# A change to a kernel

A Trainium2 kernel in raw Bass. Each change is traced through the code before it is run; then its result is given, and at the end why.

## The inputs

From the reference program:

~~~python
kernel_name = 'mk_prb_d2_jaxref_r8_6b1a92'
~~~

The reference program's inputs, by name, type and shape:

~~~text
L0_attn_hidden_states: float32 [2, 1024, 256]
L0_attn_W_qkvz: float32 [256, 12288]
L0_attn_W_ba: float32 [256, 64]
L0_attn_conv_w: float32 [8192, 4]
L0_attn_dt_bias: float32 [32]
L0_attn_A_log: float32 [32]
L0_attn_norm_w: float32 [128]
L0_attn_W_out: float32 [4096, 256]
L0_ffn_W_r: float32 [8, 256]
L0_ffn_b_r: float32 [8]
L0_ffn_W1: float32 [1024, 256]
L0_ffn_b1: float32 [1024]
L0_ffn_W2: float32 [256, 1024]
L0_ffn_b2: float32 [256]
L0_ffn_A1: float32 [8, 8, 256]
L0_ffn_B1: float32 [8, 1024, 8]
L0_ffn_A2: float32 [8, 8, 1024]
L0_ffn_B2: float32 [8, 256, 8]
L1_attn_Wq: float32 [16, 256]
L1_attn_Wk: float32 [16, 256]
L1_attn_Wog: float32 [256, 256]
L1_attn_Wig: float32 [256, 256]
L1_attn_Wo: float32 [256, 256]
L1_attn_g_norm_w: float32 [256]
L1_ffn_w_gate: float32 [256, 1024]
L1_ffn_w_up: float32 [256, 1024]
L1_ffn_w_down: float32 [1024, 256]
~~~

## The kernel

This version passes the check below. Parts that the changes do not touch are left out, as marked.

~~~python
from contextlib import ExitStack, contextmanager
import concourse.bass as bass
from concourse import mybir
F32 = mybir.dt.float32
U32 = mybir.dt.uint32
ALU = mybir.AluOpType
ACT = mybir.ActivationFunctionType
AX = mybir.AxisListType
P = 128
B, T, D = 2, 1024, 256
KT = D // P
C = T // P
NT = B * C
HK, HV, DK = 16, 32, 128
U = 4
STEPS = HK * C
PAIRS = STEPS // 2
# ... lines 18 to 20 left out
H = P // 2
MAT = H * (H + 1)
LN_EPS = 1e-5
class Step:
    def __init__(self, i, off):
        self.i, self.off = i, off
        self.live = i is not None or 0 <= off < STEPS
# ... lines 28 to 30 left out
    def at(self, scale=1, add=0):
        return self.count(scale * self.off + add, scale * SLOTS)
    def done(self, back=0):
        return self.at(1, 1 - back)
    def part(self, j, back=0):
        return self.at(2, j + 1 - back)
    def pairs(self, scale=1, add=0):
        return self.count(scale * (self.off // 2) + add, scale * SLOTS // 2)
# ... lines 39 to 43 left out
    def back(self, lag):
        return Step(self.i, self.k - lag)
# ... lines 46 to 48 left out
def phase_semaphores(nc):
    held = []
    def new(name):
        held.append(nc.alloc_semaphore(name))
        return held[-1]
    yield new
    nc.clear_and_free_semaphores(held)
    nc.all_engine_barrier()
def masks(nc, ctx):
    sb = lambda n, s, d=F32: ctx.enter_context(nc.sbuf_tensor(n, s, d))
# ... lines 59 to 66 left out
    made = ctx.enter_context(nc.semaphore("masks_made"))
    rows_made = ctx.enter_context(nc.semaphore("rows_made"))
    m["made"] = made
    with nc.Block() as block:
        @block.gpsimd
        def _(pool):
            for k in ("ident", "le", "gt", "ones", "row0", "row1"):
                last = pool.memset(m[k][:], 1.0 if k in ("le", "gt", "ones") else 0.0)
            last.then_inc(made, 1)
            pool.wait_ge(made, 1)
            pool.memset(m["row0"][0:H, :], 1.0).then_inc(rows_made, 1)
            pool.wait_ge(rows_made, 1)
            pool.memset(m["row1"][H:P, :], 1.0).then_inc(rows_made, 1)
# ... lines 80 to 84 left out
            pool.affine_select(out=m["gt"][:], in_=m["gt"][:], compare_op=ALU.is_ge, fill=0.0,
                               base=-1, pattern=[[-1, P]], channel_multiplier=1).then_inc(made, 1)
            pool.wait_ge(made, 2)
    return m
def delta_rule(nc, ins, m, l2, hd, acc, xn, xnT, gates, rows):
    S_P, S_S, S_F, S_L, S_D, S_E = 0, 1, 2, 6, 7, 8
    RING = 8
    with ExitStack() as ctx:
        sb = lambda n, sh, d=F32: ctx.enter_context(nc.sbuf_tensor(n, sh, d))
        ev = ctx.enter_context(phase_semaphores(nc))
# ... lines 95 to 99 left out
        conv = [sb(f"conv{h}", [P, 2, 4, B, H]) for h in range(2)]
        ykq = [sb(f"ykq{r}", [P, 2, 4, B, H]) for r in range(4)]
        yv = sb("yv", [P, 2, 4, B, H])
# ... lines 103 to 106 left out
        le4 = sb("le4", [P, U, H])
        rowb = [sb(f"rowb{r}", [P, U, H]) for r in range(2)]
        ET = sb("ET", [P, U, H])
        ETm = sb("ETm", [P, U, H])
        ETn = sb("ETn", [P, U, H])
        lower = sb("lower", [64, 16, 16])
        N = [sb(f"N{r}", [P, U, H]) for r in range(RING)]
        attn = [sb(f"attn{r}", [P, U, H]) for r in range(RING)]
# ... lines 115 to 121 stand in the diff
        Wb = sb("Wb", [64, 16, 16])
# ... lines 123 to 130 stand in the diff
        oq = [sb(f"oq{r}", [P, U, P]) for r in range(2)]
        zz = [sb(f"zz{r}", [P, B, 256]) for r in range(2)]
        gat = sb("gat", [P, U, P])
        gatn = sb("gatn", [P, U, P])
# ... lines 135 to 144 stand in the diff
        pKU = [bank[6 + b][:, 0:256].rearrange("p (v n) -> p v n", v=2) for b in range(B)]
        pAU = bU[3]
        half = (slice(0, H), slice(H, P))
        nd = nc.dram_tensor("blk_n", (4 * U * MAT,), F32, kind="Internal").ap()
        td = nc.dram_tensor("blk_t", (4 * U * MAT,), F32, kind="Internal").ap()
        wd = nc.dram_tensor("blk_w", (4 * U * MAT,), F32, kind="Internal").ap()
        def part_of(d, h):
# ... lines 152 to 157 stand in the diff
            "setup", "wz_in", "wo_in", "nw_in", "tz_in", "n_out", "blk_in", "t_out", "t_in", "w_out",
            "w_in"))
        (pa_mm, pb_mm, z_mm, kq_tp, v_tp, gram_mm, ks_mm, qs_mm, u_mm, up_mm, au_mm, g_tp, out_mm) = (
# ... lines 161 to 167 stand in the diff
        (acc_rdy, R_rdy, zz_rdy, y_rdy, Us_rdy, N_rdy, S_rdy, o_rdy, gat_rdy, attn_rdy) = (ev(n) for n in (
            "acc_rdy", "R_rdy", "zz_rdy", "y_rdy", "Us_rdy", "N_rdy", "S_rdy", "o_rdy", "gat_rdy", "attn_rdy"))
        tap_a = {k: ev(f"tap{k}a_rdy") for k in (2, 1, 0)}
        tap_b = {k: ev(f"tap{k}b_rdy") for k in (2, 1, 0)}
        (gs_rdy, ET_rdy, halo_rdy, sse_rdy, nrm_rdy, nn_rdy, der_rdy, o1_rdy, o2_rdy, o3_rdy, sc_rdy) = (
            ev(n) for n in ("gs_rdy", "ET_rdy", "halo_rdy", "sse_rdy", "nrm_rdy", "nn_rdy", "der_rdy",
                            "o1_rdy", "o2_rdy", "o3_rdy", "sc_rdy"))
        lower_rdy, ETn_rdy, le4_rdy = ev("lower_rdy"), ev("ETn_rdy"), ev("le4_rdy")
        rowb_in, rel_rdy = [ev(f"rowb{r}_in") for r in range(2)], ev("rel_rdy")
        base_in, tmp_rdy, row_rdy, base_rdy = ev("base_in"), ev("tmp_rdy"), ev("row_rdy"), ev("base_rdy")
        ln_st, ln_mv, ln_ve, ln_rs, ln_xn, ln_tp, ln_out = (ev("ln1_" + n) for n in (
            "st", "mv", "ve", "rs", "xn", "tp", "out"))
        qk_mm, qk_out = ev("ln1_qk_mm"), ev("ln1_qk_out")
# ... lines 181 to 183 left out
        ROWS = 14
# ... lines 185 to 192 left out
        def ends(eng, s, sem, t, back=0):
            if s.i is None:
                wait(eng, sem, min(t.done(back), STEPS))
        def upto(s, val):
            return min(val, STEPS) if s.i is None else val
        def held(eng, val):
            if not isinstance(val, int):
                eng.to_reg(val)
            return val
        def wait(eng, sem, val):
            if not (isinstance(val, int) and val <= 0):
                eng.wait_ge(sem, val)
        def last_chunk(s, back):
            return s.off(back) - (STEPS - C) if s.i is None and s.off(back) >= STEPS - C else None
# ... lines 207 to 210 left out
        with nc.Block() as block:
            @block.sync
            def _(sp):
# ... lines 214 to 219 left out
                for h in range(2):
                    sp.dma_start(part_of(td, h), zeros).then_inc(tz_in, 16)
                    sp.dma_start(part_of(wd, h), zeros).then_inc(tz_in, 16)
                def key_weights(s):
# ... lines 224 to 227 left out
                    sp.wait_ge(m["made"], 2)
# ... lines 229 to 232 left out
                    sp.dma_start(ckq[:, 0:1, :], cw[:, bass.ds(t.head(1, HK), 1), :]).then_inc(wkq_in, 16)
                    sp.dma_start(ckq[:, 1:2, :], cw[:, h, :]).then_inc(wkq_in, 16)
                def gate_weights(s):
# ... lines 236 to 239 left out
                    sp.wait_ge(m["made"], 2)
                    wait(sp, z_mm, free)
                    sp.dma_start(wz[:], wq[:, :, bass.ds(t.head(), 1), 4 * P:6 * P]).then_inc(wz_in, 16)
                def out_weights(s):
# ... lines 244 to 247 left out
                    sp.wait_ge(m["made"], 2)
                    wait(sp, out_mm, free)
                    sp.dma_start(wout[:], wo[:, bass.ds(t.head(2), 2), :]).then_inc(wo_in, 16)
                def decays(s):
# ... lines 252 to 255 left out
                    sp.wait_ge(m["made"], 2)
                    sp.wait_ge(hd["rows_out"], 64)
                    wait(sp, exp_rdy, free)
                    for b in range(B):
                        sp.dma_start(rowb[t.c % 2][half[b]].rearrange("p (s v) n -> p s (v n)", s=2),
                                     rows[t.c, b, :, bass.ds(t.head(), 1), :].rearrange("s h n -> s (h n)").partition_broadcast(H)
                                     ).then_inc(rowb_in[t.c % 2], 16)
                def value_weights(s):
                    t = s.back(S_P - 1)
                    if not t.live or t.c != 1 or (t.i is None and t.off < C):
                        return
                    free = held(sp, t.at(1, -1))
                    sp.wait_ge(m["made"], 2)
                    wait(sp, y_rdy, free)
                    h = bass.ds(t.head(), 1)
                    sp.dma_start(wv[:], wq[:, :, h, 2 * P:4 * P]).then_inc(wv_in, 16)
                    sp.dma_start(cv[:], cw[:, bass.ds(t.head(2, 2 * HK), 2), :]).then_inc(wv_in, 16)
                def base_out(s):
# ... lines 274 to 281 stand in the diff
                    wait(sp, t_in, before)
                    sp.wait_ge(tz_in, 64)
# ... lines 284 to 290 stand in the diff
                    wait(sp, x16_mm, solved)
                    for b in range(B):
                        sp.dma_start(Tp[r][half[b]].rearrange("p c u n -> p (c u) n"),
                                     matrices(td, 0, 2 * U, b)).then_inc(t_in, 16)
                    sp.wait_ge(m["made"], 2)
# ... lines 296 to 303 stand in the diff
                        return
                    made, read = held(sp, t.done()), held(sp, t.pairs(16))
                    sp.wait_ge(m["made"], 2)
                    wait(sp, N_rdy, made)
                    wait(sp, blk_in, read)
                    for b in range(B):
                        sp.dma_start(matrices(nd, U * (t.c % 2), U, b), N[t.c % RING][half[b]]).then_inc(n_out, 16)
                def base_load(s):
# ... lines 312 to 314 left out
                    sent, free = held(sp, t.at(32, 32)), held(sp, t.pairs())
                    sp.wait_ge(m["made"], 2)
                    wait(sp, n_out, sent)
                    wait(sp, base_rdy, free)
                    sp.dma_start(Bk[:], blocks(nd)).then_inc(blk_in, 16)
                def body(s):
                    base_load(s)
                    decays(s)
                    key_weights(s)
                    value_weights(s)
                    gate_weights(s)
                    out_weights(s)
                    base_out(s)
# ... lines 328 to 334 stand in the diff
                pool.memset(mhalf[:], -0.5)
                pool.memset(mkX[:], -1.0)
                pool.wait_ge(m["made"], 2)
                for u in range(U):
                    last = pool.tensor_copy(le4[half[0], u, :], m["le"][half[0], half[0]])
                last.then_inc(le4_rdy, 1)
                pool.wait_ge(le4_rdy, 1)
                for u in range(U):
                    last = pool.tensor_copy(le4[half[1], u, :], m["le"][half[1], half[1]])
# ... lines 344 to 356 left out
                def step_gates(s):
# ... lines 358 to 360 left out
                    pool.wait_ge(m["made"], 2)
                    wait(pool, S_rdy, t.part(1, 16))
                    pool.tensor_copy(gs[t.c][:].rearrange("p k u -> p (k u)"),
                                     gflat[:, bass.ds(t.at(NKIND * U), NKIND * U)]).then_inc(gs_rdy, 1)
                def derive(s):
# ... lines 366 to 369 left out
                    made, free = held(pool, t.done()), held(pool, t.done(8))
                    pool.wait_ge(m["made"], 2)
                    pool.wait_ge(ssq_rdy, made)
                    wait(pool, gatn_rdy, free)
                    pool.tensor_scalar(y[:, SSE, :], y[:, SSQ, :], 4e-6, None, ALU.add).then_inc(sse_rdy, 1)
# ... lines 375 to 380 left out
                    pool.tensor_tensor(y[:, CC, :].rearrange("p (b v) -> p b v", b=B),
                                       gs[t.c][:, BETA, :].rearrange("p (b v) -> p b v", b=B),
                                       y[:, NN, 0:2].unsqueeze(2).broadcast_to([P, B, 2]), ALU.mult).then_inc(der_rdy, 1)
                def causal(s):
# ... lines 385 to 388 left out
                    wait(pool, attn_rdy, t.done(1))
# ... lines 390 to 399 left out
                def halo(s):
# ... lines 401 to 405 left out
                    pool.wait_ge(m["made"], 2)
# ... lines 407 to 410 left out
                    else:
                        pool.tensor_copy(h[:, :, 0, :, 0:3], h[:, :, 3, :, H:H + 3]).then_inc(halo_rdy, 1)
                def out_scale(s):
# ... lines 414 to 421 left out
                    pool.wait_ge(m["made"], 2)
                    pool.wait_ge(o1_rdy, t.done())
                    pool.tensor_scalar(y[:, O2, :], y[:, O1, :], 1.0 / DK, 16e-6 * DK, ALU.mult,
                                       ALU.add).then_inc(o2_rdy, 1)
# ... lines 426 to 429 left out
                def base_start(t):
                    read, sent, begun, ones = (held(pool, v) for v in (
                        t.pairs(16, 16), t.pairs(16), t.pairs(2, 1), t.pairs(2, 2)))
                    pool.wait_ge(m["made"], 2)
                    pool.wait_ge(blk_in, read)
                    wait(pool, t_out, sent)
                    wait(pool, w_out, sent)
                    pool.tensor_tensor(Tb[:], Bk[:].rearrange("p j i -> p i j"), lower[:], ALU.mult).then_inc(base_in, 1)
                    pool.wait_ge(m["made"], 2)
# ... lines 439 to 441 left out
                def base_row(t, j):
                    tmp = btmp[:, 0:(15 - j) * j].rearrange("p (i c) -> p i c", c=j)
                    if j > 1:
                        pool.wait_ge(row_rdy, t.pairs(ROWS, j - 1))
# ... lines 446 to 448 left out
                    pool.wait_ge(tmp_rdy, t.pairs(ROWS, j))
# ... lines 450 to 469 left out
                def base_last(s):
# ... lines 471 to 475 left out
                    pool.wait_ge(m["made"], 2)
                    pool.wait_ge(row_rdy, t.pairs(ROWS, ROWS))
                    pool.tensor_copy(Wb[:], Tb[:].rearrange("p i c -> p c i")).then_inc(base_rdy, 1)
                def norm_scale(s):
# ... lines 480 to 484 left out
                    pool.tensor_scalar(lrs[:, two], lmv[:, two, 1], LN_EPS, None, ALU.add).then_inc(ln_ve, 1)
# ... lines 486 to 501 left out
            def _(pe):
# ... lines 503 to 512 left out
                def queries(s, h):
# ... lines 514 to 517 left out
                    for b in range(B):
                        i = pe.matmul(bank[7][half[b], 256:512], kq_of(t)[:, 1, quarter(t, h), b, :],
                                      S[:, 2 * b:2 * b + 2, :].rearrange("p v n -> p (v n)"), start=True, stop=True)
                    i.then_inc(qs_mm, 1)
                def x16(s):
                    t = s.back(S_L)
                    if not t.live:
                        return
                    T, Nt = Tp[t.c // 2 % 2][:, t.c % 2], N[t.c % RING]
                    loaded, before = held(pe, t.pairs(32, 32)), held(pe, t.done(1))
# ... lines 528 to 549 stand in the diff
                    if not t.live:
                        return
# ... lines 552 to 560 stand in the diff
                    if not t.live:
                        return
# ... lines 563 to 571 stand in the diff
                    if not t.live:
                        return
                    y = kq_of(t)
                    wait(pe, y_rdy, t.pairs(2, 1))
                    wait(pe, kd_rdy, t.done(1))
                    wait(pe, attn_rdy, t.done(1))
                    wait(pe, gT_rdy, t.done(S_E + 1 - S_F))
                    for j in range(2):
                        for h in range(2):
                            i = pe.transpose(bU[2][:, 2 * j + h], y[:, j, quarter(t, h)].rearrange("p b n -> p (b n)"), m["ident"][:])
                    i.then_inc(kq_tp, 1)
                def causal(s):
# ... lines 584 to 587 left out
                    wait(pe, attn_rdy, t.done(1))
# ... lines 589 to 595 left out
                def values(s):
# ... lines 597 to 599 left out
                    wait(pe, y_rdy, t.pairs(2, 2))
# ... lines 601 to 606 left out
                def project(s, j):
# ... lines 608 to 615 left out
                    if j:
                        wait(pe, acc_rdy, t.done(S_E + 1))
                        ends(pe, s, vb_rdy, t, S_F + 1)
                        ends(pe, s, braw_rdy, t, 1)
                    else:
                        wait(pe, zz_rdy, upto(s, t.done(S_L + 1)))
# ... lines 622 to 628 left out
                def zproj(s, h):
# ... lines 630 to 632 left out
                    if h == 0:
                        pe.wait_ge(wz_in, t.head(16, 16))
                        wait(pe, araw_rdy, upto(s, t.done(-S_L)))
# ... lines 636 to 642 left out
                def solve(s, h):
# ... lines 644 to 646 left out
                    ready, solved = held(pe, t.part(h)), held(pe, t.done())
                    pe.wait_ge(m["made"], 2)
                    wait(pe, R_rdy, ready)
                    wait(pe, w3_rdy, solved)
# ... lines 651 to 665 left out
                def attend(s, h):
# ... lines 667 to 669 left out
                    solved, made, read = held(pe, t.part(h)), held(pe, t.done()), held(pe, t.done(1))
                    pe.wait_ge(m["made"], 2)
                    wait(pe, Us_rdy, solved)
                    wait(pe, attn_rdy, made)
# ... lines 674 to 679 left out
                def gated_tp(s):
# ... lines 681 to 684 left out
                    wait(pe, kd_rdy, upto(s, t.done(S_F - S_E)))
                    wait(pe, attn_rdy, upto(s, t.done(S_F - S_E)))
# ... lines 687 to 692 left out
                def project_out(s):
# ... lines 694 to 698 left out
                    wait(pe, vb_rdy, upto(s, t.done(S_F - S_E)))
# ... lines 700 to 704 left out
                def norm_tp(s):
                    c = last_chunk(s, S_E + 3)
                    if c is None or c >= C:
                        return
                    pe.wait_ge(ln_xn, c + 1)
                    pe.wait_ge(kd_rdy, STEPS)
                    pe.wait_ge(gT_rdy, min(STEPS - C + c + 4, STEPS))
                    if c:
                        pe.wait_ge(ln_out, c)
                    for k in range(KT):
                        for h in range(2):
                            i = pe.transpose(bU[2][:, 2 * k + h], xn[:, 2 * c + h, k * P:(k + 1) * P], m["ident"][:])
                    i.then_inc(ln_tp, 1)
                def low_rank(s):
                    c = last_chunk(s, S_E + 4)
# ... lines 720 to 726 stand in the diff
                        n = 2 * c + h
                        for k in range(KT):
                            i = pe.matmul(bank[5][:, 32 * h:32 * h + 32], xnT[:, k, n * P:(n + 1) * P], l2["wqkT"][:, k, :],
                                          start=(k == 0), stop=(k == KT - 1))
                    i.then_inc(qk_mm, 1)
                def body(s):
                    keys(s, 0)
# ... lines 734 to 759 left out
            def _(act):
                act.wait_ge(setup, 4)
                act.wait_ge(nw_in, 16)
                def silu(s):
# ... lines 764 to 768 left out
                    if t.c % 2:
                        wait(act, v_tp, t.at(1, -1))
                    else:
                        wait(act, qs_mm, t.at(2, -12))
# ... lines 773 to 776 left out
                def ztanh(s):
# ... lines 778 to 782 left out
                    act.activation(zz[t.c % 2][:], bB[1], ACT.Tanh, scale=0.5).then_inc(zt_rdy, 1)
# ... lines 784 to 801 left out
                def clamp(s):
# ... lines 803 to 805 left out
                    act.wait_ge(rowb_in[t.c % 2], t.pairs(32, 32))
# ... lines 807 to 882 left out
                def low_rank_ev(s):
# ... lines 884 to 887 left out
                    act.activation(l2["qk"][:, 2 * c:2 * c + 2, :].rearrange("p n d -> p (n d)"), bank[5][:, 0:64],
                                   ACT.Copy).then_inc(qk_out, 1)
# ... lines 890 to 908 left out
            def _(dve):
# ... lines 910 to 914 left out
                def accumulate(s):
# ... lines 916 to 920 left out
                    dve.tensor_tensor(a, a, bank[0][:], ALU.add).then_inc(acc_rdy, 1)
                def norm_stats(s):
# ... lines 923 to 925 left out
                    dve.wait_ge(acc_rdy, STEPS - C + c + 1)
# ... lines 927 to 942 left out
                def rhs(s, h):
# ... lines 944 to 949 left out
                    for v in range(2):
                        u = 2 * h + v
                        i = dve.scalar_tensor_tensor(out=R[:, u, :], in0=pKS[:, v], scalar=gs[t.c][:, NGAM, u:u + 1],
                                                     in1=vb[t.c % RING][:, u, :], op0=ALU.mult, op1=ALU.add)
                    i.then_inc(R_rdy, 1)
                def gate(s):
# ... lines 956 to 958 left out
                    dve.wait_ge(zt_rdy, t.done())
                    z = zz[t.c % 2]
                    dve.scalar_tensor_tensor(out=z[:], in0=z[:], scalar=1.0, in1=bB[1], op0=ALU.add,
                                             op1=ALU.mult).then_inc(zz_rdy, 1)
                def xev16(s):
                    t = s.back(S_L)
                    if not t.live:
# ... lines 966 to 992 stand in the diff
                        return
                    y = (yv if t.c % 2 else kq_of(t))[:].rearrange("p j c b n -> p (j c b n)")
                    dve.wait_ge(tanh_rdy, t.done())
                    dve.scalar_tensor_tensor(out=y, in0=y, scalar=1.0,
                                             in1=conv[t.c % 2][:].rearrange("p j c b n -> p (j c b n)"), op0=ALU.add,
                                             op1=ALU.mult).then_inc(y_rdy, 1)
                def uscale(s, h):
# ... lines 1000 to 1005 left out
                    dve.tensor_tensor(Us[:, two], pU, ty[t.c][:, CC, two].unsqueeze(2).broadcast_to([P, 2, P]),
                                      ALU.mult).then_inc(Us_rdy, 1)
                def strict(s):
# ... lines 1009 to 1013 left out
                    wait(dve, x16_mm, t.done(RING))
                    wait(dve, n_out, t.at(32, 32 - 32 * RING))
                    split = lambda a: a.rearrange("p (s v) n -> p s v n", s=2)
                    dve.tensor_tensor(split(N[t.c % RING][:]), split(ETn[:]),
                                      pGram[:, :, 0, :].unsqueeze(2).broadcast_to([P, 2, 2, H]), ALU.mult).then_inc(N_rdy, 1)
                def attention(s):
# ... lines 1020 to 1026 left out
                    dve.tensor_tensor(split(attn[t.c % RING][:]), split(ETm[:]),
                                      pGram[:, :, 1, :].unsqueeze(2).broadcast_to([P, 2, 2, H]), ALU.mult).then_inc(attn_rdy, 1)
# ... lines 1029 to 1039 left out
                def output(s):
# ... lines 1041 to 1046 left out
                    dve.tensor_tensor(gat[:], oq[t.c % 2][:], pAU, ALU.add).then_inc(o_rdy, 1)
# ... lines 1048 to 1051 left out
                def tap(s, j, ks):
# ... lines 1053 to 1058 left out
                    for k in ks:
                        if k < 2:
                            dve.wait_ge(done[k + 1], t.done())
                        y = conv[h][:, j].rearrange("p c b n -> p (c b) n")
                        dve.scalar_tensor_tensor(out=y, in0=raw[h][:, j, :, :, k:k + H].rearrange("p c b n -> p (c b) n"),
                                                 scalar=cw[:, j, k:k + 1], in1=y, op0=ALU.mult,
                                                 op1=ALU.add).then_inc(done[k], 1)
                def body(s):
# ... lines 1067 to 1072 stand in the diff
                    output(s)
                    update(s, 0)
                    silu(s)
                    tap(s, 0, (2,))
                    rhs(s, 1)
                    strict(s)
                    add_w2(s)
                    uscale(s, 1)
# ... lines 1081 to 1089 left out
ER, FT = E8 * RK, FFN // P
GA = ER + E8
def routed_tiles(nc, ctx):
    sb = lambda n, sh, d=F32: ctx.enter_context(nc.sbuf_tensor(n, sh, d))
# ... lines 1094 to 1100 left out
def front(nc, ins, m, l2, r, hd, x, xn, xnT):
# ... lines 1102 to 1104 left out
    with ExitStack() as ctx:
        tmp = lambda n, sh, d=F32: ctx.enter_context(nc.sbuf_tensor(n, sh, d))
        sem = ctx.enter_context(phase_semaphores(nc))
# ... lines 1108 to 1127 left out
        half = tmp("ln_half", [P, NT])
# ... lines 1129 to 1149 left out
        with nc.Block() as block:
# ... lines 1151 to 1183 left out
            def _(pool):
                sb_, leb, gtb, midb = sameb, l2["leb"], l2["gtb"], l2["midb"]
                pool.iota(ii[:], pattern=[[1, E8]], base=0, channel_multiplier=0)
                pool.memset(half[:], -0.5).then_inc(pool_rdy, 1)
# ... lines 1188 to 1202 left out
                pool.tensor_scalar(rstd[:], mv[:, :, 1], LN_EPS, None, ALU.add).then_inc(ve_rdy, 1)
                pool.wait_ge(ve_rdy, 1)
                pool.tensor_tensor(rstd[:], rstd[:], half[:], ALU.pow).then_inc(rstd_rdy, 1)
# ... lines 1206 to 1217 left out
            def _(pe):
                def bank(g):
# ... lines 1220 to 1304 left out
            def _(act):
                def bank(g):
# ... lines 1307 to 1348 left out
            def _(v):
                over = lambda t: t.unsqueeze(2).broadcast_to([P, NT, E8])
                rows = lambda t: t[:].unsqueeze(1).broadcast_to([P, NT, E8])
# ... lines 1352 to 1376 left out
                v.tensor_reduce(mx[:], pr[:], AX.X, ALU.add).then_inc(r_dve, 1)
# ... lines 1378 to 1408 left out
                v.tensor_tensor(rd[:], m["ident"][:].unsqueeze(1).broadcast_to([P, NT, P]),
                                rs[:].unsqueeze(2).broadcast_to([P, NT, P]), ALU.mult).then_inc(r_rd, 1)
# ... lines 1411 to 1416 left out
def routed_loop(nc, ins, m, l2, r, hd, x, xn, xnT, gates, rows):
    w1T, w2A, b1c, b2r, b1a, b1d, b2m, topw, wsum, sel, z1T, rb, wba, dtb, alog = (r[k] for k in (
        "w1T", "w2A", "b1c", "b2r", "b1a", "b1d", "b2m", "topw", "wsum", "sel", "z1T", "rb", "wba", "dtb", "alog"))
    with ExitStack() as ctx:
        sb = lambda n, sh, d=F32: ctx.enter_context(nc.sbuf_tensor(n, sh, d))
        sem = ctx.enter_context(phase_semaphores(nc))
# ... lines 1423 to 1451 left out
        with nc.Block() as block:
            @block.tensor
            def _(pe):
# ... lines 1455 to 1486 left out
                def down(n):
                    s, at = n // 4, n % 4 * P
# ... lines 1489 to 1575 left out
            def _(v):
                def start_sum(n):
                    if n >= 2:
                        v.wait_ge(x_rdy, n - 1)
                    v.scalar_tensor_tensor(out=yacc[n % 2][:], in0=b2r[:], scalar=wsum[:, n:n + 1], in1=x[:, n, :],
                                           op0=ALU.mult, op1=ALU.add).then_inc(y_rdy, 1)
                def sums(g):
# ... lines 1583 to 1586 left out
                    v.tensor_tensor(part, part, psB[:, g % 2, :], ALU.add).then_inc(s1_rdy, 1)
                def both(g):
# ... lines 1589 to 1594 left out
                    v.tensor_tensor(part, part, h0[s % 2][:, f, :], ALU.add).then_inc(hb_rdy, 1)
                def masked(n):
# ... lines 1597 to 1600 left out
                    v.tensor_tensor(z2[n % 2][:], psY[:, n % 2, D:D + 2 * ER].rearrange("p (k e r) -> p k e r", e=E8, r=RK),
                                    sel[:, n].unsqueeze(3).broadcast_to([P, 2, E8, RK]), ALU.mult).then_inc(z2_rdy, 1)
# ... lines 1603 to 1607 left out
                def weighted(n):
                    v.wait_ge(y_rdy, n + 1)
                    v.wait_ge(ub_mm, n + 1)
                    v.scalar_tensor_tensor(out=yacc[n % 2][:], in0=psY[:, n % 2, 0:D], scalar=topw[:, n:n + 1],
                                           in1=yacc[n % 2][:], op0=ALU.mult, op1=ALU.add).then_inc(yw_rdy, 1)
                def end_sum(n):
                    v.wait_ge(yw_rdy, n + 1)
                    v.wait_ge(y_mm, n + 1)
                    v.tensor_tensor(x[:, n, :], yacc[n % 2][:], psZ[:, P:P + D], ALU.add).then_inc(x_rdy, 1)
                def gate_sum():
# ... lines 1618 to 1620 left out
                    v.tensor_tensor(xa[:], bav[:, :, :, 2:4],
                                    dtb[:].rearrange("p (a h q) -> p a h q", a=1, q=2).broadcast_to([P, NT, HK, 2]),
                                    ALU.add).then_inc(dve_rdy, 1)
                def gate_log():
                    v.wait_ge(act_rdy, 4)
                    v.scalar_tensor_tensor(out=l1[:], in0=xa[:].rearrange("p n h q -> p (n h q)"), scalar=0.0, in1=l1[:],
                                           op0=ALU.max, op1=ALU.add).then_inc(gate_self, 1)
# ... lines 1628 to 1632 left out
                def gate_out():
                    gf = gth[:].rearrange("p n h q -> p (n h q)")
                    v.tensor_scalar(gf, gf, 1.0, 0.5, ALU.add, ALU.mult).then_inc(gate_self, 1)
# ... lines 1636 to 1639 left out
                def gate_end():
# ... lines 1641 to 1645 left out
                    v.memset(steps[:, :, C - 1, DEC:GLAST1 + 1, 2:4], 0.0).then_inc(gate_self, 1)
# ... lines 1647 to 1670 left out
def second_layer(nc, ins, m, l2, x, xn, xnT, out):
    DQ, H2 = 16, 64
    F, FT = 1024, 8
    with ExitStack() as ctx:
        sb = lambda n, sh, d=F32: ctx.enter_context(nc.sbuf_tensor(n, sh, d))
        sem = ctx.enter_context(phase_semaphores(nc))
        wg = sb("wg", [P, KT, F])
        wu = sb("wu", [P, KT, F])
        wd = sb("wd", [P, FT, D])
# ... lines 1680 to 1683 left out
        with ExitStack() as c2:
            tmp = lambda n, sh: c2.enter_context(nc.sbuf_tensor(n, sh, F32))
# ... lines 1686 to 1694 left out
            pe_s, act_s, dve_s, pk_zero = (c2.enter_context(nc.semaphore("ag_" + n)) for n in ("pe", "act", "dve", "zero"))
            with nc.Block() as block:
                @block.sync
                def _(sp):
                    sp.dma_start(wg[:], ins["L1_ffn_w_gate"].rearrange("(k p) f -> p k f", p=P)).then_inc(wide_in, 16)
                    sp.dma_start(wu[:], ins["L1_ffn_w_up"].rearrange("(k p) f -> p k f", p=P)).then_inc(wide_in, 16)
                    sp.dma_start(wd[:], ins["L1_ffn_w_down"].rearrange("(t p) d -> p t d", p=P)).then_inc(wide_in, 16)
# ... lines 1702 to 1732 left out
                def _(v):
# ... lines 1734 to 1739 left out
                    v.tensor_reduce(sm[:], q[:], AX.X, ALU.add).then_inc(dve_s, 1)
# ... lines 1741 to 1745 left out
                    v.tensor_scalar(kf, kf, 1.0, 0.5, ALU.add, ALU.mult).then_inc(dve_s, 1)
# ... lines 1747 to 1762 left out
        at = sb("at", [P, P])
        S = sb("a_S", [2 * DQ, D])
# ... lines 1765 to 1787 left out
        bU, bH, bY, bT, bA, bO = (ctx.enter_context(nc.psum_tensor("t_" + i, [P, 512], F32)) for i in (
# ... lines 1789 to 1796 left out
        a_rdy, c_rdy, w_rdy, w2_rdy, w3_rdy, k_rdy, hs_rdy = (sem("sp_" + n) for n in (
# ... lines 1798 to 1802 left out
        def wait(eng, s, val):
            if val > 0:
                eng.wait_ge(s, val)
        with nc.Block() as block:
# ... lines 1807 to 1826 left out
            def _(pe):
# ... lines 1828 to 1854 left out
                def attend(n):
# ... lines 1856 to 1858 left out
                    pe.matmul(bO[:, 0:D], at[:], xn[:, n, :], start=False, stop=True).then_inc(o_mm, 1)
# ... lines 1860 to 1921 left out
            def _(s):
# ... lines 1923 to 1952 left out
                def size(n, i):
                    s.wait_ge(h_rdy[i], n + 1)
                    wait(s, c_rdy, n)
                    half = slice(i * 512, (i + 1) * 512)
                    s.activation(a[:, half], h[n % 2][:, half], ACT.Abs).then_inc(a_rdy, 1)
# ... lines 1958 to 1981 left out
            def _(v):
                a4 = a[:].rearrange("p (g j) -> p g j", j=4)
                v.wait_ge(init, 1)
                def accumulate(n):
                    v.wait_ge(y_mm, n + 1)
                    v.scalar_tensor_tensor(out=x[:, n, :], in0=bY[:, 0:D], scalar=0.5, in1=x[:, n, :], op0=ALU.mult,
                                           op1=ALU.add).then_inc(x_rdy, 1)
                def mean(n):
                    v.wait_ge(ss_rdy, n + 1)
                    wait(v, rs_rdy, n)
                    v.tensor_scalar(s1[:], ss[n % 2][:], 1.0 / D, LN_EPS, ALU.mult, ALU.add).then_inc(s1_rdy, 1)
# ... lines 1993 to 2005 left out
                def hidden(n, i):
# ... lines 2007 to 2014 left out
                    v.tensor_tensor(h[n % 2][:, i * 512:(i + 1) * 512], hg[:, i, :], bU[:], ALU.mult).then_inc(h_rdy[i], 1)
                def causal(n):
                    v.wait_ge(a_mm, n + 1)
                    wait(v, o_mm, n)
                    v.tensor_tensor(at[:], bA[:, 0:P], leb[:], ALU.mult).then_inc(at_rdy, 1)
                def state(n):
                    v.wait_ge(s_mm, n + 1)
                    wait(v, s_rdy, n)
                    v.scalar_tensor_tensor(out=S[:], in0=S[:], scalar=GL[:, n:n + 1], in1=bA[0:2 * DQ, 0:D],
                                           op0=ALU.mult, op1=ALU.add).then_inc(s_rdy, 1)
                def sparsify(n):
                    v.wait_ge(a_rdy, 2 * n + 2)
                    wait(v, w3_rdy, n)
# ... lines 2028 to 2035 left out
                    v.tensor_tensor(wins[:, :, 2:4], wins[:, :, 2:4], d2[:], ALU.subtract).then_inc(w2_rdy, 1)
                    v.wait_ge(w2_rdy, n + 1)
                    v.tensor_tensor(wins[:, :, 0:1], wins[:, :, 0:1], d3[:], ALU.add)
                    v.tensor_tensor(wins[:, :, 3:4], wins[:, :, 3:4], d3[:], ALU.subtract).then_inc(w3_rdy, 1)
                    v.wait_ge(w3_rdy, n + 1)
# ... lines 2041 to 2059 left out
def build(nc, ins, out):
    with ExitStack() as ctx:
        sb = lambda n, sh, d=F32: ctx.enter_context(nc.sbuf_tensor(n, sh, d))
# ... lines 2063 to 2075 left out
        with ExitStack() as c2:
            gates = c2.enter_context(nc.sbuf_tensor("gates", [P, STEPS, NKIND, U], F32))
            rows = nc.dram_tensor("decay_rows", (C, B, 2, HK, P), F32, kind="Internal").ap()
# ... lines 2079 to 2133 left out
~~~

## The check

Each version is built for the chip and then run in the instruction-level simulator with its race detector on. The run must end, and the outputs must be finite and agree with the reference within bounds. A version can fail by a data race, a semaphore race, a deadlock, NaN or inf, wrong values, a read of memory that it has not written, or a refusal by the build. The simulator fills memory that was never written with NaN and refuses most reads of bytes that still belong to an earlier tile.

## Change 1, to the kernel above

~~~diff
--- before.py
+++ after.py
@@ -115,7 +115,8 @@
         kd = [sb(f"kd{r}", [P, U, P]) for r in range(RING)]
         vb = [xn[:, 2 * r:2 * r + 2, :].rearrange("p n (v d) -> p (n v) d", v=2) for r in range(RING)]
         Tp = [sb(f"Tp{r}", [P, 2, U, 64]) for r in range(2)]
-        Wp = [sb(f"Wp{r}", [P, 2, U, 64]) for r in range(2)]
+        Wp = [sb(f"Wp{r}", [P, 3, 2, 2, 64]) for r in range(2)]
+        TURNED, W_V0, W_V1 = range(3)
         Wf = [sb(f"Wf{r}", [P, U, H]) for r in range(2)]
         Bk = sb("Bk", [64, 16, 16])
         Tb = sb("Tb", [64, 16, 16])
@@ -123,8 +124,9 @@
         btmp = sb("btmp", [64, 64])
         mkX = sb("mkX", [P, P])
         mkP = sb("mkP", [P, 64])
-        Xs = sb("Xs", [P, U, 64])
-        Wk = [sb(f"Wk{r}", [P, U, 64]) for r in range(2)]
+        Xs = sb("Xs", [P, 2, 2, 64])
+        Xh = sb("Xh", [P, 2, 64])
+        Wk = [sb(f"Wk{r}", [P, 2, 2, 64]) for r in range(2)]
         S = sb("S", [P, U, P])
         R = sb("R", [P, U, P])
         Us = sb("Us", [P, U, P])
@@ -135,10 +137,12 @@
         gT = sb("gT", [P, U, P])
         junk = sb("sq_kq", [P, U, P], mybir.dt.bfloat16)
         junkg = sb("sq_gat", [P, U, P], mybir.dt.bfloat16)
-        bank = [ctx.enter_context(nc.psum_tensor(f"bank{i}", [P, 512], F32)) for i in range(8)]
-        bU = [b[:].rearrange("p (u n) -> p u n", u=U) for b in bank]
-        bB = [b[:].rearrange("p (b n) -> p b n", b=B) for b in bank]
-        pX, pW = (bank[4][:, 256 * h:256 * h + 256].rearrange("p (u n) -> p u n", u=U) for h in range(2))
+        series = ctx.enter_context(nc.psum_tensor("series", [P, 2, 512], F32))
+        bank = [series[:, i - 4] if i in (4, 5) else ctx.enter_context(nc.psum_tensor(f"bank{i}", [P, 512], F32))
+                for i in range(8)]
+        bU = [b[:, :].rearrange("p (u n) -> p u n", u=U) for b in bank]
+        bB = [b[:, :].rearrange("p (b n) -> p b n", b=B) for b in bank]
+        pX, pXh, pW = (series[:, :, P * q:P * q + P].rearrange("p j (s n) -> p j s n", s=2) for q in range(3))
         pGram = bank[2][:, 0:256].rearrange("p (s j n) -> p s j n", s=2, j=2)
         pKS, pU = (bank[6][:, 256 * h:256 * h + 256].rearrange("p (v n) -> p v n", v=2) for h in range(2))
         pQS = bank[7][:, 256:512].rearrange("p (v n) -> p v n", v=2)
@@ -152,6 +156,8 @@
             return bass.AP(tensor=d.tensor, offset=h * 2 * U * MAT, ap=[[2 * U * MAT // P, P], [1, 2 * U * MAT // P]])
         def matrices(d, first, n, b):
             return bass.AP(tensor=d.tensor, offset=(2 * first + b) * MAT, ap=[[H, H], [2 * MAT, n], [1, H]])
+        def of_v(d, b, v, n):
+            return bass.AP(tensor=d.tensor, offset=(2 * v + b) * MAT, ap=[[H, H], [4 * MAT, n], [1, H]])
         def blocks(d):
             return bass.AP(tensor=d.tensor, offset=0, ap=[[16 * (H + 1), 64], [H, 16], [1, 16]])
         (setup, wz_in, wo_in, nw_in, tz_in, n_out, blk_in, t_out, t_in, w_out, w_in) = (ev(n) for n in (
@@ -161,7 +167,7 @@
             ev(n) for n in ("pa_mm", "pb_mm", "z_mm", "kq_tp", "v_tp", "gram_mm", "ks_mm", "qs_mm", "u_mm",
                             "up_mm", "au_mm", "g_tp", "out_mm"))
         (x16_mm, w1_mm, w2_mm, w3_mm) = (ev(n) for n in ("x16_mm", "w1_mm", "w2_mm", "w3_mm"))
-        (xs_rdy, w1_rdy, w2_rdy, w3_rdy) = (ev(n) for n in ("xs_rdy", "w1_rdy", "w2_rdy", "w3_rdy"))
+        (xs_rdy, xh_rdy, w1_rdy, w2_rdy, w3_rdy) = (ev(n) for n in ("xs_rdy", "xh_rdy", "w1_rdy", "w2_rdy", "w3_rdy"))
         (tanh_rdy, zt_rdy, oq_rdy, ssq_rdy, exp_rdy, kd_rdy, vb_rdy, ssg_rdy, araw_rdy, braw_rdy, gT_rdy, gatn_rdy) = (
             ev(n) for n in ("tanh_rdy", "zt_rdy", "oq_rdy", "ssq_rdy", "exp_rdy", "kd_rdy", "vb_rdy", "ssg_rdy",
                             "araw_rdy", "braw_rdy", "gT_rdy", "gatn_rdy"))
@@ -274,8 +280,8 @@
                     t = s.back(S_F + 3)
                     if not t.live or t.c % 2:
                         return
-                    rows, made, before, sent, solved = (held(sp, v) for v in (
-                        t.pairs(ROWS, ROWS), t.pairs(1, 1), t.pairs(32), t.pairs(16, 16), t.at(1, -2)))
+                    rows, made, before, w_before, sent, solved = (held(sp, v) for v in (
+                        t.pairs(ROWS, ROWS), t.pairs(1, 1), t.pairs(32), t.pairs(96), t.pairs(16, 16), t.at(1, -2)))
                     r = t.c // 2 % 2
                     sp.wait_ge(m["made"], 2)
                     wait(sp, row_rdy, rows)
@@ -284,7 +290,7 @@
                     sp.dma_start(blocks(td), Tb[:]).then_inc(t_out, 16)
                     sp.wait_ge(m["made"], 2)
                     wait(sp, base_rdy, made)
-                    wait(sp, w_in, before)
+                    wait(sp, w_in, w_before)
                     sp.dma_start(blocks(wd), Wb[:]).then_inc(w_out, 16)
                     sp.wait_ge(m["made"], 2)
                     wait(sp, t_out, sent)
@@ -296,8 +302,9 @@
                     wait(sp, w_out, sent)
                     wait(sp, w3_rdy, solved)
                     for b in range(B):
-                        sp.dma_start(Wp[r][half[b]].rearrange("p c u n -> p (c u) n"),
-                                     matrices(wd, 0, 2 * U, b)).then_inc(w_in, 16)
+                        sp.dma_start(Wp[r][half[b], W_V0].rearrange("p c s n -> p (c s) n"), of_v(wd, b, 0, 4)).then_inc(w_in, 16)
+                        sp.dma_start(Wp[r][half[b], W_V1].rearrange("p c s n -> p (c s) n"), of_v(wd, b, 1, 4)).then_inc(w_in, 16)
+                        sp.dma_start(Wp[r][half[1 - b], TURNED].rearrange("p c s n -> p (c s) n"), of_v(wd, b, 1, 4)).then_inc(w_in, 16)
                 def dump(s):
                     t = s.back(S_F)
                     if not t.live:
@@ -328,7 +335,7 @@
                     dump(s)
                 pipeline(sp, body)
                 sp.wait_ge(t_in, 32 * PAIRS)
-                sp.wait_ge(w_in, 32 * PAIRS)
+                sp.wait_ge(w_in, 96 * PAIRS)
             @block.gpsimd
             def _(pool):
                 pool.memset(S[:], 0.0).then_inc(setup, 1)
@@ -528,22 +535,34 @@
                     pe.wait_ge(m["made"], 2)
                     wait(pe, t_in, loaded)
                     wait(pe, w3_rdy, before)
-                    for u in range(U):
-                        for h in half:
-                            i = pe.matmul(pX[h, u], Nt[h, u, :], T[h, u, :], start=True, stop=True)
+                    c = last_chunk(s, S_E + 5)
+                    if c is not None:
+                        pe.wait_ge(qk_out, c + 1)
+                    for j in range(2):
+                        for b in range(B):
+                            p, u = half[b], 2 * j
+                            pe.matmul(pX[p, 0, j], Nt[p, u, :], T[p, u, :], start=True, stop=True)
+                            pe.matmul(pX[half[1 - b], 1, j], Nt[p, u + 1, :], T[p, u + 1, :], start=True, stop=True)
+                    for j in range(2):
+                        for p in half:
+                            u = 2 * j + 1
+                            i = pe.matmul(pXh[p, 0, j], Nt[p, u, :], T[p, u, :], start=True, stop=True)
                     i.then_inc(x16_mm, 1)
                 def w1(s):
                     t = s.back(S_L)
                     if not t.live:
                         return
-                    W = Wp[t.c // 2 % 2][:, t.c % 2]
-                    loaded, done = held(pe, t.pairs(32, 32)), held(pe, t.done())
+                    W = Wp[t.c // 2 % 2][:, :, t.c % 2]
+                    loaded, done = held(pe, t.pairs(96, 96)), held(pe, t.done())
                     pe.wait_ge(m["made"], 2)
                     wait(pe, w_in, loaded)
                     wait(pe, xs_rdy, done)
-                    for u in range(U):
-                        for h in half:
-                            i = pe.matmul(pW[h, u], Xs[h, u, :], W[h, u, :], start=True, stop=True)
+                    wait(pe, xh_rdy, done)
+                    for j in range(2):
+                        for b in range(B):
+                            p, q = half[b], half[1 - b]
+                            pe.matmul(pW[p, 0, j], Xs[p, 0, j, :], W[p, W_V0, j, :], start=True, stop=True)
+                            i = pe.matmul(pW[p, 1, j], Xs[q, 1, j, :], W[q, TURNED, j, :], start=True, stop=True)
                     i.then_inc(w1_mm, 1)
                 def w2(s):
                     t = s.back(S_L)
@@ -552,9 +571,11 @@
                     done = held(pe, t.done())
                     pe.wait_ge(m["made"], 2)
                     wait(pe, w1_rdy, done)
-                    for u in range(U):
-                        for h in half:
-                            i = pe.matmul(pX[h, u], Xs[h, u, :], Wk[0][h, u, :], start=True, stop=True)
+                    for j in range(2):
+                        for b in range(B):
+                            p, q = half[b], half[1 - b]
+                            pe.matmul(pX[p, 1, j], Xs[p, 0, j, :], Wk[0][p, 0, j, :], start=True, stop=True)
+                            i = pe.matmul(pX[q, 0, j], Xh[p, j, :], Wk[0][p, 1, j, :], start=True, stop=True)
                     i.then_inc(w2_mm, 1)
                 def w3(s):
                     t = s.back(S_L)
@@ -563,9 +584,11 @@
                     done = held(pe, t.done())
                     pe.wait_ge(m["made"], 2)
                     wait(pe, w2_rdy, done)
-                    for u in range(U):
-                        for h in half:
-                            i = pe.matmul(pW[h, u], Xs[h, u, :], Wk[1][h, u, :], start=True, stop=True)
+                    for j in range(2):
+                        for b in range(B):
+                            p, q = half[b], half[1 - b]
+                            pe.matmul(pW[p, 0, j], Xs[p, 0, j, :], Wk[1][p, 1, j, :], start=True, stop=True)
+                            i = pe.matmul(pW[p, 1, j], Xs[q, 1, j, :], Wk[1][q, 0, j, :], start=True, stop=True)
                     i.then_inc(w3_mm, 1)
                 def front_tp(s):
                     t = s.back(S_F - 1)
@@ -720,7 +743,7 @@
                     if c is None or c >= C:
                         return
                     pe.wait_ge(ln_out, c + 1)
-                    pe.wait_ge(attn_rdy, STEPS)
+                    pe.wait_ge(w3_rdy, min(STEPS - C + c + S_E + 4 - S_L + 1, STEPS))
                     if c:
                         pe.wait_ge(qk_out, c)
                     for h in range(2):
@@ -966,27 +989,36 @@
                         return
                     dve.wait_ge(x16_mm, t.done())
                     wait(dve, w3_mm, t.done(1))
-                    dve.tensor_tensor(Xs[:], pX, mkP[:].unsqueeze(1).broadcast_to([P, U, 64]), ALU.mult
+                    dve.tensor_tensor(Xs[:], pX, mkP[:].unsqueeze(1).unsqueeze(1).broadcast_to([P, 2, 2, 64]), ALU.mult
                                       ).then_inc(xs_rdy, 1)
+                def xev_home(s):
+                    t = s.back(S_L)
+                    if not t.live:
+                        return
+                    dve.wait_ge(x16_mm, t.done())
+                    wait(dve, w2_mm, t.done(1))
+                    dve.tensor_tensor(Xh[:], pXh[:, 0], mkP[:].unsqueeze(1).broadcast_to([P, 2, 64]), ALU.mult
+                                      ).then_inc(xh_rdy, 1)
                 def add_w1(s):
                     t = s.back(S_L)
                     if not t.live:
                         return
                     dve.wait_ge(w1_mm, t.done())
-                    dve.tensor_tensor(Wk[0][:], Wp[t.c // 2 % 2][:, t.c % 2], pW, ALU.add).then_inc(w1_rdy, 1)
+                    dve.tensor_tensor(Wk[0][:], Wp[t.c // 2 % 2][:, W_V0:W_V1 + 1, t.c % 2], pW, ALU.add).then_inc(w1_rdy, 1)
                 def add_w2(s):
                     t = s.back(S_L)
                     if not t.live:
                         return
                     dve.wait_ge(w2_mm, t.done())
-                    dve.tensor_tensor(Wk[1][:], Wp[t.c // 2 % 2][:, t.c % 2], pX, ALU.add).then_inc(w2_rdy, 1)
+                    dve.tensor_tensor(Wk[1][:], Wp[t.c // 2 % 2][:, TURNED:W_V0 + 1, t.c % 2], pX, ALU.add).then_inc(w2_rdy, 1)
                 def add_w3(s):
                     t = s.back(S_L)
                     if not t.live:
                         return
                     dve.wait_ge(w3_mm, t.done())
                     wait(dve, u_mm, t.part(1, 4))
-                    dve.tensor_tensor(Wf[t.c % 2][:], Wp[t.c // 2 % 2][:, t.c % 2], pW, ALU.add).then_inc(w3_rdy, 1)
+                    dve.tensor_tensor(Wf[t.c % 2][:].rearrange("p (s v) n -> p v s n", s=2),
+                                      Wp[t.c // 2 % 2][:, W_V0:W_V1 + 1, t.c % 2], pW, ALU.add).then_inc(w3_rdy, 1)
                 def silu(s):
                     t = s.back(S_S)
                     if not t.live:
@@ -1067,6 +1099,7 @@
                     rhs(s, 0)
                     accumulate(s)
                     xev16(s)
+                    xev_home(s)
                     uscale(s, 0)
                     gate(s)
                     add_w1(s)
~~~

### Trace

1. Hunks in order.
- `Wp` becomes [P,3,2,2,64], planes `TURNED, W_V0, W_V1` = 0,1,2.
- `Xs` and `Wk` become [P,2,2,64]; `Xh` [P,2,64] is new.
- `bank[4]` and `bank[5]` become the two rows of `series`. `pX`, `pXh`, `pW` take columns 0:128, 128:256, 256:384 of both banks.
- `of_v` is a new DRAM pattern; `xh_rdy` is a new semaphore.
- `base_out` issues six loads on `w_in`, whose counts go from 32 to 96.
- `x16`, `w1`, `w2`, `w3` are rewritten over both banks; `x16` gains a wait on `qk_out`.
- `low_rank` waits on `w3_rdy` instead of `attn_rdy`.
- `xev16` and `add_w1..3` are reshaped; `xev_home` is new and follows `xev16`.

2. Space and operands. PSUM holds six single banks plus two, so eight. `Wp` grows 2 × 1024 B and `Xh` adds 512 B per partition; the total cannot be formed. `pX[p, k, j]` is bank 4+k, columns 64j:64j+64, inside one bank. Each new VectorE instruction has one PSUM input, and both inputs start at partition 0. A later step of 512 fp32 in PSUM reaches the next bank of the same partition, as the Trainium skill's "SBUF — State Buffer" measures. Patterns have at most three free dimensions.

3. Do the loads fetch the right matrices? `matrices(wd, 0, 8, b)` places matrix k = 4c+u at (2k+b)·MAT. `of_v` index i sits at (2(2i+v)+b)·MAT, so k = 2i+v. With i = 2c+s this is u = 2s+v, the order of `"p (s v) n -> p v s n"`. The highest start is (2+1+12)·MAT = 15·MAT, plus 4096 elements, under 16·MAT. All three planes are written on both halves: b=0 writes `TURNED` on `half[1]`, b=1 on `half[0]`.

4. `w_in` counts. Six loads × 16 = 96 per pair. Pair 0: `w_before` 0, `w1` waits 96. Pair 1: the store to `wd` waits 96, and the loads wait `w_out` at 32, so they are issued only after the earlier 96 arrived. Last pair 63: 63·96+96 = 6144 = `96 * PAIRS`. No threshold can be filled by a later pair's increments. `wait(sp, w3_rdy, solved)` still stands before the overwrite of `Wp[r]`, and `add_w3` is its last reader.

5. Row tiles. The Trainium skill's "PSUM — Partial Sum Buffer" forbids two row tiles writing one bank and quadrant at once. Row = operand half, column = output half.
- `x16` first loop: b=0 writes (row 0, bank 4, half 0) and (row 0, bank 5, half 1); b=1 writes (row 1, bank 4, half 1) and (row 1, bank 5, half 0). `pXh` writes bank 4 with row equal to half, agreeing.
- `w1`, `w3`: bank 4 row p into half p; bank 5 row q into half p. Same map as `x16`.
- `w2`: bank 5 row p into half p; bank 4 row p into half q. The map is reversed, but `wait(pe, w1_rdy, done)` precedes it and `wait(pe, w2_rdy, done)` follows it.
- `w3` to the next `x16`: `wait(pe, w3_rdy, before)`.
Every matmul has `start=True, stop=True`, so cleared bits cost nothing.

6. Values. `Xs[p,0,j]` holds X of u=2j, batch p. `Xs[q,1,j]` holds X of u=2j+1, batch b, on the other half. `Xh[p,j]` is the same odd X at home. `mkP` served both halves before; its fill is left out.
- `w1`: `pW[p,0,j]` = even product at home; `pW[p,1,j]` uses `Xs[q,1,j]` with `TURNED` on q, both batch b, landing at home. `add_w1` adds `W_V0`, `W_V1`.
- `w2`: `pX[p,1,j]` is even at home; `pX[q,0,j]` is odd, turned. `add_w2` adds planes `TURNED`, `W_V0` to indices 0, 1, which match.
- `w3`: even reads `Wk[1][p,1,j]`, odd reads `Wk[1][q,0,j]` with `Xs[q,1,j]`; both land at home, and `add_w3` writes `Wf` at u = 2s+v.
The algebra equals the old recurrence.

7. `xev_home` reads bank 4, columns 128:256. The next TensorE write there is `w1`, held by `wait(pe, xh_rdy, done)`. The overwrite of `Xh` waits `w2_mm` of the previous step, its only reader. `w2` reads `Xh` after `w1_rdy`, which follows `w1_mm` and so `xh_rdy`. Step 0: `x16_mm` ≥ 1, `w2_mm` wait 0 skipped. Step 127: 128 and 127. Both neighbours, `xev16` and `uscale`, touch other SBUF tiles.

8. The tail. `low_rank` has off = 120+c+12, so c=0 runs at off 132. Its wait is min(120+c+7, 128): 127 for c=0, 128 afterwards. At off 132 the series step is 126, whose `add_w3` raises `w3_rdy` to 127. This needs `w3(s)` before `low_rank(s)` in the TensorE body; that order is left out. `x16` at off 133 (step 127, the last live one) has c = 133−13−120 = 0 and waits `qk_out` ≥ 1, after ScalarE has read `bank[5][:, 0:64]`. For c=1 `low_rank` waits 128, after all series work. Earlier `x16` calls get `None`.

9. Was bank 5 free? The series now writes and reads it in every step. The replaced line `pe.wait_ge(attn_rdy, STEPS)` guarded `low_rank`'s write of bank 5, which suggests an earlier user whose last reader raised `attn_rdy`. The printed `attention` reads `pGram`, which is `bank[2][:, 0:256]`, and `front_tp` and `gated_tp` wait on `attn_rdy` before reusing bank 2. `low_rank` still waits `ln_out` ≥ c+1, after `norm_tp`, which waits `kd_rdy` ≥ `STEPS`. Named bank users: 0 in `accumulate`, 1 in `ztanh`/`gate`, 2 above, 3 as `pAU`, 6 and 7 as `pKS`, `pU`, `pQS`, `pKU`. `zproj` waits `araw_rdy` and `project` j=0 waits `zz_rdy`, which places both in bank 1; `project` j=1 waits `acc_rdy`, `vb_rdy` and `project_out` waits `vb_rdy`, which places those with `values` in bank 0. That accounting leaves no loop user for bank 5, though the bodies of `values`, `causal` and `project` are left out.

10. Removed wait. `attn_rdy` reaches 128 at step 127 of stage `S_F` = 2, off 129. TensorE's `gated_tp` wait on `attn_rdy` comes earlier in its stream (capped at `STEPS` by `upto`), so the old guarantee holds before off 132.

11. Weighing. No printed line gives a certain fault. Counts, indices and row tiles agree. Remaining risks, in order: an unprinted user of bank 5 racing the series; the place of `low_rank` in the TensorE body, which could deadlock at off 132; a build refusal of outputs on the opposite half or of `bank` entries that are now views. The riskiest new access is `x16` of step 127 writing `pX[half[1 - b], 1, j]` over `low_rank`'s columns 0:64 of bank 5, closed by `pe.wait_ge(qk_out, c + 1)`. The version is expected to pass.

Verdict before the run: it passes the check (chance of passing: 66 in 100).

### Result

The version passed the check. It also gave the right result on a Trainium2 chip.

## Why change 1 passed

A near version failed with a data race:

~~~text
PsumBankConflict: PSUM bank conflict (core 0): PE WRITE(series) and the earlier DVE READ(series) both use PSUM bank 0, partitions 0-31, and nothing orders them: the earlier instruction is DVE instruction #344 and engine PE is only synchronized with DVE instructions through #343.
Prior Instruction I-13337 : DVE TensorTensor wait:S[x16_mm]>=1 out=[dt.float32@Xh_set:[[128, 128], [1, 128]]] in=[dt.float32@series_set+128:[[1024, 128], [1, 128]], dt.float32@mkP_set:[[64, 128], [0, 2], [1, 64]]] op=AluOpType.mult  update:S[xh_rdy]++1
[cut]
~~~

From that version to this one:

~~~diff
--- before.py
+++ after.py
@@ -558,4 +558,5 @@
                     wait(pe, w_in, loaded)
                     wait(pe, xs_rdy, done)
+                    wait(pe, xh_rdy, done)
                     for j in range(2):
                         for b in range(B):
@@ -570,5 +571,4 @@
                     done = held(pe, t.done())
                     pe.wait_ge(m["made"], 2)
-                    wait(pe, xh_rdy, done)
                     wait(pe, w1_rdy, done)
                     for j in range(2):
@@ -1100,6 +1100,6 @@
                     accumulate(s)
                     xev16(s)
+                    xev_home(s)
                     uscale(s, 0)
-                    xev_home(s)
                     gate(s)
                     add_w1(s)
~~~

The most exposed place was the new `xev_home`, which makes VectorE read `pXh[:, 0]`, columns 128:256 of `series[:, 0]` (`bank[4]`). The next TensorE write into that bank is `w1`, into `pW[p, 0, j]`, columns 256:384. The columns are disjoint, but the Trainium skill's "PSUM — Partial Sum Buffer" states that two engines on one bank and quadrant collide whichever columns they touch, and the message applies the same rule: "both use PSUM bank 0, partitions 0-31, and nothing orders them".

The near version had `wait(pe, xh_rdy, done)` in `w2`, the reader of `Xh`, which protects the SBUF data but not the bank. Apart from `m["made"]`, its `w1` waited only on `w_in` and `xs_rdy`, and `xs_rdy` comes from `xev16`, earlier in the VectorE stream than `xev_home`. The message names the read: I-13337, waiting on `x16_mm`>=1, reading `series_set+128`, writing `Xh_set`, raising `xh_rdy`. The writer's line is cut; it is likely a `w1` matmul, the first TensorE write of `series` after `x16`.

This version puts `wait(pe, xh_rdy, done)` in `w1`, before its matmuls. `w2` needs no wait of its own: `wait(pe, w1_rdy, done)` follows `w1_mm`, which follows `xh_rdy`. The third hunk moves `xev_home` before `uscale`; none of the three hunks is run alone. The passing version also gave the right result on a chip.

The trace in hindsight. Step 7 decided it: it paired the `xev_home` read with `w1`'s write and closed it with `wait(pe, xh_rdy, done)`, the line the near version lacked there. Step 11 ranked another access as riskiest, the last `x16` against `low_rank`; no run shows that wait removed.

One remark of step 7 is too wide: `xev16` shares the SBUF tile `mkP` with `xev_home`, though both only read it.

Step 6 rested on the left-out fill of `mkP`, step 8 on the left-out TensorE body order, and step 9 on bank assignments inferred from waits. The pass settles all three doubts of step 11: no racing user of bank 5 was reported, no deadlock occurred in the tail, and the build accepted the opposite-half outputs and the views.

To carry over. When a change adds a VectorE read of a PSUM bank that matmuls also write, check that the next matmul into the same bank and quadrant is ordered after that read, even at disjoint columns. A wait placed only before the consumer of the SBUF result can come too late.
